# Expert-weight turning: contiguous w_nat loads, 32-column matmuls against the identity, the matching output order, and a reordered Sync and GpSimd schedule around the turn steps

A Trainium2 kernel in raw Bass, reviewed for correctness before it was run.

## The reference

~~~python
import numpy as np
import jax
import jax.numpy as jnp
def _softmax(x, axis=-1):
    return jax.nn.softmax(x, axis=axis)
def _gelu(x):
    return jax.nn.gelu(x, approximate=True)
def _silu(x):
    return jax.nn.silu(x)
def _sigmoid(x):
    return jax.nn.sigmoid(x)
def _layernorm(x, axis=-1, eps=1e-05):
    m = jnp.mean(x, axis=axis, keepdims=True)
    v = jnp.var(x, axis=axis, keepdims=True)
    return (x - m) / jnp.sqrt(v + eps)
def _scatter_add(tgt, idx, src, axis=0):
    return tgt.at[idx].add(src)
def _segment_sum(src, seg, n):
    return jax.ops.segment_sum(src, seg, n)
kernel_name = 'mk_xattn_ffn_d1_seqx_r4_a34fef'
def setup_inputs(seed: int=0):
    np.random.seed(seed)
    _w = jnp.asarray
    def _rec_inputs():
        import jax
        import jax.numpy as jnp
        _rk = jax.random.key(seed)
        x = -0.0002928 + 1 * jax.random.normal(jax.random.fold_in(_rk, 1), (16, 112, 256), jnp.float32)
        _lenS = 112 - jax.random.randint(jax.random.fold_in(_rk, 7), (16,), 0, max(1, 112 // 4) + 1, jnp.int32)
        _lenS2 = 375 - jax.random.randint(jax.random.fold_in(_rk, 8), (16,), 0, max(1, 375 // 4) + 1, jnp.int32)
        _ctx_1024P = jax.random.normal(jax.random.fold_in(_rk, 11), (16, 16, 256), jnp.float32)
        _ctx_1024c = jax.random.dirichlet(jax.random.fold_in(_rk, 511), 0.3 * jnp.ones((16,), jnp.float32), (16, 375))
        _ctx_1024t = jnp.einsum('bsk,bkd->bsd', _ctx_1024c, _ctx_1024P)
        _ctx_1024t = _ctx_1024t * jax.lax.rsqrt(jnp.mean(jnp.square(_ctx_1024t)) + 1e-12) * 0.953939
        ctx_1024 = -1.39393e-06 + 0.999914 * (_ctx_1024t + 0.3 * jax.random.normal(jax.random.fold_in(_rk, 611), (16, 375, 256), jnp.float32))
        return (x, ctx_1024)
    x, ctx_1024 = _rec_inputs()
    def _L0_xattn_setup():
        import jax, jax.numpy as jnp
        import numpy as np
        EMBED_DIM = 256
        NUM_HEADS = 16
        HEAD_DIM = EMBED_DIM // NUM_HEADS
        SCALE = HEAD_DIM ** (-0.5)
        key = jax.random.key(seed)
        ks = jax.random.split(key, 8)
        B, Nq, Nkv, C = (2, 512, 512, EMBED_DIM)
        s = C ** (-0.5)
        return {'q': jax.random.normal(ks[0], (B, Nq, C), dtype=jnp.float32), 'kv': jax.random.normal(ks[1], (B, Nkv, C), dtype=jnp.float32), 'w_q': jax.random.normal(ks[2], (C, C), dtype=jnp.float32) * s, 'b_q': jnp.zeros((C,), dtype=jnp.float32), 'w_kv': jax.random.normal(ks[3], (C, 2 * C), dtype=jnp.float32) * s, 'b_kv': jnp.zeros((2 * C,), dtype=jnp.float32), 'w_out': jax.random.normal(ks[4], (C, C), dtype=jnp.float32) * s, 'b_out': jnp.zeros((C,), dtype=jnp.float32)}
    _L0_xattn_all = _L0_xattn_setup()
    _L0_xattn_in = {k: v for k, v in _L0_xattn_all.items() if k in ('w_q', 'b_q', 'w_kv', 'b_kv', 'w_out', 'b_out')}
    del _L0_xattn_all
    def _L0_ffn_setup():
        import jax, jax.numpy as jnp
        import numpy as np
        H = 256
        DFF = 1024
        E = 8
        B = 8
        S = 128
        INIT_LAMBDA = 0.2
        key = jax.random.key(seed)
        ks = jax.random.split(key, 9)
        hidden_states = jax.random.normal(ks[0], (S, B, H), dtype=jnp.float32)
        gW1 = 0.01 * jax.random.normal(ks[1], (H, H), dtype=jnp.float32)
        gb1 = jnp.zeros((H,), dtype=jnp.float32)
        gW2 = 0.01 * jax.random.normal(ks[2], (E, H), dtype=jnp.float32)
        gb2 = jnp.full((E,), INIT_LAMBDA, dtype=jnp.float32)
        sc1 = 1.0 / np.sqrt(H)
        sc2 = 1.0 / np.sqrt(DFF)
        eW1 = sc1 * jax.random.normal(ks[3], (E, DFF, H), dtype=jnp.float32)
        eb1 = sc1 * jax.random.normal(ks[4], (E, DFF), dtype=jnp.float32)
        eW2 = sc2 * jax.random.normal(ks[5], (E, H, DFF), dtype=jnp.float32)
        eb2 = sc2 * jax.random.normal(ks[6], (E, H), dtype=jnp.float32)
        return {'hidden_states': hidden_states, 'gW1': gW1, 'gb1': gb1, 'gW2': gW2, 'gb2': gb2, 'eW1': eW1, 'eb1': eb1, 'eW2': eW2, 'eb2': eb2}
    _L0_ffn_all = _L0_ffn_setup()
    _L0_ffn_in = {k: v for k, v in _L0_ffn_all.items() if k in ('gW1', 'gb1', 'gW2', 'gb2', 'eW1', 'eb1', 'eW2', 'eb2')}
    del _L0_ffn_all
    return {'x': x, 'ctx_1024': ctx_1024, 'L0_xattn_w_q': _L0_xattn_in['w_q'], 'L0_xattn_b_q': _L0_xattn_in['b_q'], 'L0_xattn_w_kv': _L0_xattn_in['w_kv'], 'L0_xattn_b_kv': _L0_xattn_in['b_kv'], 'L0_xattn_w_out': _L0_xattn_in['w_out'], 'L0_xattn_b_out': _L0_xattn_in['b_out'], 'L0_ffn_gW1': _L0_ffn_in['gW1'], 'L0_ffn_gb1': _L0_ffn_in['gb1'], 'L0_ffn_gW2': _L0_ffn_in['gW2'], 'L0_ffn_gb2': _L0_ffn_in['gb2'], 'L0_ffn_eW1': _L0_ffn_in['eW1'], 'L0_ffn_eb1': _L0_ffn_in['eb1'], 'L0_ffn_eW2': _L0_ffn_in['eW2'], 'L0_ffn_eb2': _L0_ffn_in['eb2']}
def reference(x, ctx_1024, L0_xattn_w_q, L0_xattn_b_q, L0_xattn_w_kv, L0_xattn_b_kv, L0_xattn_w_out, L0_xattn_b_out, L0_ffn_gW1, L0_ffn_gb1, L0_ffn_gW2, L0_ffn_gb2, L0_ffn_eW1, L0_ffn_eb1, L0_ffn_eW2, L0_ffn_eb2):
    import jax
    import jax.numpy as jnp
    def _L0_xattn_ref(q, kv, w_q, b_q, w_kv, b_kv, w_out, b_out):
        import jax, jax.numpy as jnp
        import numpy as np
        EMBED_DIM = 256
        NUM_HEADS = 16
        HEAD_DIM = EMBED_DIM // NUM_HEADS
        SCALE = HEAD_DIM ** (-0.5)
        B, Nq, C = q.shape
        _, Nkv, _ = kv.shape
        H, D = (NUM_HEADS, HEAD_DIM)
        qp = (q @ w_q + b_q).reshape(B, Nq, H, D).transpose(0, 2, 1, 3)
        kvp = (kv @ w_kv + b_kv).reshape(B, Nkv, 2, H, D).transpose(2, 0, 3, 1, 4)
        kp, vp = (kvp[0], kvp[1])
        attn = jnp.einsum('bhqd,bhkd->bhqk', qp, kp) * SCALE
        attn = jax.nn.softmax(attn, axis=-1)
        out = jnp.einsum('bhqk,bhkd->bhqd', attn, vp)
        out = out.transpose(0, 2, 1, 3).reshape(B, Nq, C)
        return out @ w_out + b_out
    def _L0_ffn_ref(hidden_states, gW1, gb1, gW2, gb2, eW1, eb1, eW2, eb2):
        import jax, jax.numpy as jnp
        import numpy as np
        H = 256
        DFF = 1024
        E = 8
        B = 8
        S = 128
        INIT_LAMBDA = 0.2
        x = jnp.transpose(hidden_states, (1, 0, 2))
        h = jax.nn.relu(jnp.einsum('bsh,oh->bso', x, gW1) + gb1)
        gate = jnp.einsum('bsh,eh->bse', h, gW2) + gb2
        g = gate.mean(axis=1)
        W1 = jnp.einsum('be,eoi->boi', g, eW1)
        b1 = g @ eb1
        W2 = jnp.einsum('be,eoi->boi', g, eW2)
        b2 = g @ eb2
        y = jax.nn.relu(jnp.einsum('bsi,boi->bso', x, W1) + b1[:, None, :])
        y = jnp.einsum('bsi,boi->bso', y, W2) + b2[:, None, :]
        return jnp.transpose(y, (1, 0, 2))
    x = x + _L0_xattn_ref(_layernorm(x, axis=-1), ctx_1024, L0_xattn_w_q, L0_xattn_b_q, L0_xattn_w_kv, L0_xattn_b_kv, L0_xattn_w_out, L0_xattn_b_out)
    x = x + _L0_ffn_ref(_layernorm(x, axis=-1), L0_ffn_gW1, L0_ffn_gb1, L0_ffn_gW2, L0_ffn_gb2, L0_ffn_eW1, L0_ffn_eb1, L0_ffn_eW2, L0_ffn_eb2)
    return x
_drawn_inputs = setup_inputs
def setup_inputs(seed=0):
    import zlib
    import numpy as np
    out = dict(_drawn_inputs(seed))
    spreads = {'L0_xattn_b_q': (0.0, 0.417),
     'L0_xattn_b_kv': (0.0, 0.1),
     'L0_xattn_b_out': (0.0, 0.1),
     'L0_ffn_gb1': (0.0, 0.661),
     'L0_ffn_gb2': (0.20000000298023224, 0.2)}
    factors = {'L0_ffn_gW1': 8.0, 'L0_ffn_eb1': 4.924, 'L0_ffn_eb2': 3.748}
    for name, (base, spread) in spreads.items():
        noise = np.random.default_rng([zlib.crc32(name.encode()), seed]).standard_normal(out[name].shape)
        drawn = base * np.exp(spread * noise) if base else spread * noise
        out[name] = jnp.asarray(drawn.astype(out[name].dtype))
    for name, factor in factors.items():
        out[name] = (out[name] * factor).astype(out[name].dtype)
    return out
~~~

## The kernel before

This version passed the check below.

Parts that the change does not touch are left out, as marked.

~~~python
from contextlib import ExitStack
import concourse.bass as bass
from concourse import mybir
F32 = mybir.dt.float32
F32R = mybir.dt.float32r
BF16 = mybir.dt.bfloat16
I32 = mybir.dt.int32
ALU = mybir.AluOpType
ACT = mybir.ActivationFunctionType
AX_X = mybir.AxisListType.X
P = 128
B, NQ, C = 16, 112, 256
NKV = 375
KVE = NKV + 1
KVP = 384
CH = KVP // P
CHROWS = [P, P, NKV - 2 * P]
H, D = 16, 16
HH = H // 2
HQ = H // 4
SCALE = float(D) ** -0.5
EPS = 1e-5
MAGIC = 0x5EF759DF
ROOT_STEPS = 3
ROOTS = 3
ROOT_OPS = 1 + 4 * ROOT_STEPS
T = B * NQ
DFF, E = 1024, 8
IT = C // P
OT = DFF // P
GB = 4
NG = B // GB
GW = GB * NQ
VW = 2 * D
PAIRS = NQ // 2
GRP = PAIRS // 4
CHUNKS = 4 * OT
HALVES = 16
PRODUCTS = 6
SLOTS = 8
TILE = E * SLOTS
UNIT_FROM = [0, 4, 7, 11, GRP]
UNITS = len(UNIT_FROM) - 1
QROWS = 6 * D
SROWS = QROWS + 2
# ... lines 46 to 66 left out
FIRST_STEP, LOOP_STEP, LOOPS, LAST_STEP = -1, 2, 5, 17
EARLY = 3
# ... lines 69 to 80 left out
def build(nc, x, ctx_t, wq, wk, wv, wo, bo, gw1, small, gb2, w1, eb, w2, out):
    with ExitStack() as stack:
        def psum(name, shape, dt=F32):
            return stack.enter_context(nc.psum_tensor(name, shape, dt))
        def sem(name):
            return stack.enter_context(nc.semaphore(name))
# ... lines 87 to 100 left out
        KEEP = 4736
        at_keep = (nc.sbuf_usable_end - KEEP) // 64 * 64
        keep = Region(at_keep, nc.sbuf_usable_end)
        ident = keep.take("ident", [P, P], F32)
        ident_b = keep.take("ident_b", [P, P], BF16)
        ident_e = keep.take("ident_e", [E, E], F32)
# ... lines 107 to 114 left out
        gate_parts = keep.take("gate_parts", [E, 3, NQ], BF16)
        max_rows = keep.take("max_rows", [D, 2, NQ], BF16)
        stats = keep.take("stats", [NQ, 6], F32)
        mean_var = keep.take("mean_var", [NQ, B, 2], F32)
        half_var = keep.take("half_var", [NQ, B], F32)
        magic = keep.take("magic", [NQ, B], I32)
        one_half = keep.take("one_half", [NQ, B], F32)
        half_bits = keep.take("half_bits", [NQ, B], I32)
        root_tmp = keep.take("root_tmp", [NQ, B], F32)
        rstd = keep.take("rstd", [NQ, B], F32)
        maxima = keep.take("maxima", [NQ, 2, H], F32)
        max_parts = keep.take("max_parts", [NQ, 2, 2, HH], BF16)
        recip = keep.take("recip", [NQ, H], F32)
        lasting = Region(start, at_keep)
        ring = lasting.take("ring", [P, P // 2, P], BF16)
        w_nat = lasting.take("w_nat", [P, 2, E, P // 2], F32)
        w_split = lasting.take("w_split", [P, 3, 8, P], BF16)
        w_rest = lasting.take("w_rest", [P, 8, P], F32)
        spread = lasting.take("spread", [P, NQ], BF16)
        spread_wide = lasting.take("spread_wide", [P, GRP, 4, 2, B], BF16)
        eb_ring = lasting.take("eb_ring", [P, DFF + C], BF16)
        xt = lasting.take("xt", [P, IT, PAIRS, 3, B], F32)
        at_ffn = lasting.at
        ffn = Region(at_ffn, at_keep)
        y = ffn.take("y", [P, GRP, C], F32)
        z = ffn.take("z", [P, GRP, P], F32)
        ht = ffn.take("ht", [P, PAIRS, 3, B], F32)
        wb = [ffn.take(f"wb{n}", [P, NQ, P], F32) for n in range(2)]
        pre = Region(start, at_ffn)
        xq = pre.take("xq", [NQ, 2, GB, C], F32)
        xqt_high = pre.take("xqt_high", [P, 2, IT, GW], F32R)
# ... lines 146 to 180 left out
        g_relu = gate.take("g_relu", [P, 2, GW], F32)
        h_sums = gate.take("h_sums", [P, 2, NG, NQ], F32)
        biases = Region(start, start + size([P, P // 2, P], BF16))
        eb_rest = biases.take("eb_rest", [E, DFF + C], F32)
        eb_parts = biases.take("eb_parts", [E, 3, DFF + C], BF16)
        q_parts = [nc.alloc_sbuf_tensor_at("q_parts0", [P, 3, GB, 2, NQ], BF16, offset=at_probs), q_parts1, q_parts2,
                   nc.alloc_sbuf_tensor_at("q_parts3", [P, 3, GB, 2, NQ], BF16, offset=start)]
        assert size([P, 3, GB, 2, NQ], BF16) <= size([NQ, 2, GB, C], F32)
        WQ, WK, WV, WO, GW1 = range(5)
        k_dram = nc.dram_tensor("k_dram", [2, 3, D, H * KVP], BF16, kind="Internal").ap()
        q_dram = nc.dram_tensor("q_dram", [B, 3, D, H * NQ], BF16, kind="Internal").ap()
        xmid_dram = nc.dram_tensor("xmid_dram", [T, C], F32, kind="Internal").ap()
        split_dram = nc.dram_tensor("split_dram", [CHUNKS, 3, P, 8 * P], BF16, kind="Internal").ap()
        banks = psum("banks", [P, 8, 512])
        ps_max = [banks[:, 0:2, :], banks[:, 2:4, :]]
        ps_max_t = banks[0:D, 2, 384:448].bitcast(BF16)[:, 0:NQ]
        ps_sc = banks[:, 4:6, :]
        ps_qt = [banks[:, 0:2, :], banks[:, 2:4, :]]
        ps_q = banks[:, 4:6, :]
        ps_o = banks[:, 6, :]
        ps_w = banks[:, 7, :]
        ps_xt = banks[:, 7, C:C + 2 * NQ]
        x_loaded = [sem(f"x_loaded{g}") for g in range(NG)]
        w_loaded = [sem(f"w_loaded{n}") for n in range(5)]
        small_loaded, late_loaded = sem("small_loaded"), sem("late_loaded")
        ones_set, zero_set, ident_set = sem("ones_set"), sem("zero_set"), sem("ident_set")
        minus_set = sem("minus_set")
        stack_set, pad_set = sem("stack_set"), sem("pad_set")
        w_high_done = sem("w_high_done")
        w_low_done = [sem(f"w_low_done{n}") for n in range(5)]
# ... lines 211 to 247 left out
        out_stored = sem("out_stored")
        def three(pe, out_ap, left, right, tiles, stop_last=True):
            n = 0
            for a, b in ((0, 0), (0, 1), (1, 0)):
# ... lines 252 to 254 left out
            return last
        def queries_stored(eng, g):
            if g == 0:
                eng.wait_ge(q_first_stored, 16)
            eng.wait_ge(q_stored[g], 16 * (GB - 1 if g == 0 else GB))
        GATE_STEP = B - 1
        GATE_BANKS = [0, 1, 2, 3, 0, 1, 2, 3]
        ORDER = [("in", 0, 0), ("in", 0, 1)]
# ... lines 263 to 265 left out
        OUTS_UPTO = [sum(kind == "out" for kind, _, _ in ORDER[:m]) for m in range(CHUNKS + 1)]
        SEVEN = (1, 3, 5, 7, 9, 11, 13)
        def on_dve(half):
            n, q = half // HALVES, half % HALVES
            if n == 0:
                return q in (1, 3, 6, 9, 11, 14)
            return q % 2 == 1 if first_half(n - 1) else q in SEVEN
        def dve_halves(half):
            return sum(on_dve(k) for k in range(half + 1))
        def act_halves(half):
            return half + 1 - dve_halves(half)
        TURN_AHEAD = TURN_EARLY = 3
        TURN_STEP = B - TURN_EARLY
        PRODUCT_PARTS = (0, 0, 0, 1, 1, 2)
# ... lines 280 to 285 left out
        def period(n, form, turn, hidden, value):
# ... lines 287 to 289 left out
            def values(start, end):
                for g in range(start, end):
                    value(n, g)
            turn(n + TURN_AHEAD, 0)
            turn(n + TURN_AHEAD, 1)
            both(0)
            if not hidden_before(n):
# ... lines 297 to 325 left out
        UNIT, TAKEN = {}, []
# ... lines 327 to 351 left out
            eng.wait_ge(unit_mm, sum(who != "turn" for who, count in TAKEN[:v + 1]))
        def unit_taken(eng, v):
            if v < 0:
                return
            who, count = TAKEN[v]
            eng.wait_ge({"act": unit_act, "dve": unit_dve, "turn": turn_copied}[who], count)
        def turn_bank(m, w):
            return 7 if m < TURN_EARLY else 6 + turn_unit(m, w) % 2
        def groups(u):
            return slice(UNIT_FROM[u], UNIT_FROM[u + 1]), P * (UNIT_FROM[u + 1] - UNIT_FROM[u])
        def form_bank(half):
            return 2 * (half % 3)
        def formed(bank):
            return banks[:, bank:bank + 2, 0:4 * NQ].rearrange("p t (r b) -> p b t r", r=4)
        def outputs_of(n, q):
            return wb[n % 2][:].rearrange("p b (k t) -> p b k t", k=2)[:, :, :, 4 * q:4 * q + 4]
        block = stack.enter_context(nc.Block())
        @block.sync
        def _(sp):
            def load_x(g):
                sp.dma_start(x_all[:, GB * g:GB * g + GB, :],
                             x[GB * g:GB * g + GB].rearrange("b q c -> q b c")).then_inc(x_loaded[g], 16)
            def load_w(n, w):
                sp.dma_start(w_f32[:, n], w).then_inc(w_loaded[n], 16)
            def load_context(b):
                if not b.exists:
                    return
                need(sp, c_high_done, b.times(1, -1))
                need(sp, c_low_done, b.times(1, -1))
                dram = ctx_t[:, b.times(1), :, :] if b.i is None else ctx_t[:, bass.ds(b.times(1), 1), :, :]
                sp.dma_start(c_raw[:, b.slot, :, 0:NKV], dram).then_inc(c_loaded[b.slot], 16)
            def load_queries(b, h):
                if b.i is None and b.c < NG:
                    sp.wait_ge(q_first_stored, 16)
                    if b.c > 0:
                        queries_stored(sp, 0)
                elif b.i is not None and h == 0:
                    queries_stored(sp, 2)
                    queries_stored(sp, 3)
                need(sp, sc_mm, b.times(12, -24 + 6 * (h + 1)))
                cols = slice(h * HH * NQ, (h + 1) * HH * NQ)
                q = q_dram[b.times(1)] if b.i is None else q_dram[bass.ds(b.times(1), 1)].rearrange("a p d t -> (a p) d t")
                for row, part, reps in ((0, 0, 3), (3 * D, 1, 2), (5 * D, 2, 1)):
                    src = q[part:part + 1, :, cols].to_broadcast([reps, D, HH * NQ])
                    sp.dma_start(q_stack[row:row + reps * D, b.slot, cols], src).then_inc(stack_loaded[b.slot][h], 16)
            def load_keys(b, h):
                need(sp, k_stored, b.times(16, 16))
# ... lines 399 to 431 left out
            sp.wait_ge(minus_set, 1)
            sp.dma_start(k_stack[QROWS:SROWS].rearrange("p s h t -> p (s h t)"), minus_ones[:]).then_inc(stack_set, 16)
            load_w(WO, wo)
            sp.dma_start(bo_row[:], bo.to_broadcast([NQ, C])).then_inc(late_loaded, 16)
# ... lines 436 to 452 left out
            for load in (load_queries, load_keys):
                load(Batch(1), 1)
            def step(s):
                if s.i is None and s.c == FIRST_STEP:
                    return
                if (s + -2).exists:
                    b = s + -2
                    need(sp, xmid_done, b.times(1, 1))
                    dst = xmid_dram.rearrange("(b q) c -> b q c", q=NQ)
                    dst = dst[b.times(1)] if b.i is None else dst[bass.ds(b.times(1), 1)].rearrange("a q c -> (a q) c")
                    sp.dma_start(dst, x_mid[:, b.slot, :]).then_inc(xmid_stored[b.slot], 16)
                b = s + 1
                if b.exists_from(2):
                    load_queries(b, 1)
                    load_keys(b, 1)
                if s.exists_from(1):
                    load_maxima(s, 1)
                load_context(s + 4)
                if s.i is None and s.c == 1:
                    store_queries(2, (2, 3), q_stored[2])
                b = s + 2
                if b.exists:
                    store_keys(b)
                    load_queries(b, 0)
                if (s + 1).exists:
                    load_maxima(s + 1, 0)
                if s.i is None and s.c == 0:
                    store_queries(1, (3,), q_stored[1])
                if s.i is None and s.c == 1:
                    store_queries(3, (0,), q_stored[3])
                if b.exists:
                    load_keys(b, 0)
                if s.i is None and s.c == 0:
                    store_queries(2, (0, 1), q_stored[2])
                if s.i is None and s.c == 1:
                    store_queries(3, range(1, GB), q_stored[3])
                    queries_stored(sp, 1)
                if s.i is None and s.c == TURN_STEP - 1:
                    sp.wait_ge(q_mm, 2 * NG)
                    sp.dma_start(eb_rest[:], eb).then_inc(eb_loaded, 16)
                    load_natural(0)
                if s.i is None and s.c == TURN_STEP:
                    sp.wait_ge(eb_cut, 4)
                    sp.wait_ge(eb_zeroed, 1)
                    for n, piece in enumerate(PRODUCT_PARTS):
                        sp.dma_start(eb_ring[n:TILE:SLOTS], eb_parts[:, piece]).then_inc(eb_ready, 16)
                if s.i is None and s.c == TURN_STEP + 1:
                    load_natural(1)
                    store_split(0)
                if s.i is None and s.c == TURN_STEP + 2:
                    load_natural(2)
                    load_ring(0, 0)
                    load_ring(0, 1)
                    store_split(1)
                if s.i is None and s.c == TURN_STEP + 3:
                    load_natural(3)
            def load_natural(m):
                if not turns_alive(m):
                    return
                need(sp, turn_mm, 2 * m)
                kind, i, a = ORDER[m]
                for t in range(2):
                    cols = slice(P // 2 * t, P // 2 * t + P // 2)
                    if kind == "in":
                        src = w1.rearrange("(e s) p k n -> p e s k n", s=2)[:, :, i // 4, a,
                                                                           P * (i % 4):P * (i % 4) + P]
                        sp.dma_start(w_nat[:, t], src[:, :, cols]).then_inc(nat_loaded, 16)
                        continue
                    src = w2.rearrange("(e c) p k n -> p e c k n", c=OT // 2)[:, :, i // 2, i % 2, :]
                    for part in range(2):
                        half = src.rearrange("p e (j n) -> p e j n", j=2)[:, :, part, P * a:P * a + P]
                        sp.dma_start(w_nat[:, t].rearrange("p (e j) n -> p e j n", j=2)[:, :, part],
                                     half[:, :, cols]).then_inc(nat_loaded, 16)
            def store_split(m):
                if turns_alive(m):
                    sp.wait_ge(turn_low, m + 1)
                    sp.dma_start(split_dram[m].rearrange("c p f -> p c f"),
                                 w_split[:].rearrange("p c q i -> p c (q i)")).then_inc(turn_stored, 16)
            def load_ring(m, part):
                if turns_alive(m):
                    sp.wait_ge(turn_stored, 16 * (m + 1))
                    need(sp, form_mm, HALVES * (m - 1) + HALVES // 2 * (part + 1))
                    if m == 0:
                        sp.wait_ge(ring_zeroed, 1)
                    for n, piece in enumerate(PRODUCT_PARTS):
                        src = split_dram[m, piece].rearrange("(r k) f -> r k f", r=2 * E)
                        sp.dma_start(ring[n:P:SLOTS, 32 * part:32 * part + 32, :].rearrange("p s i -> p (s i)"),
                                     src[:, 4 * part:4 * part + 4, :]).then_inc(ring_loaded[part], 16)
            steps(sp, step)
            load_ring(1, 0)
            load_ring(1, 1)
            store_split(2)
            for slot in range(2):
                sp.wait_ge(xmid_stored[slot], 16 * B // 2)
            sp.wait_ge(xt_mm, B)
            mids = xmid_dram.rearrange("(s h j g) c -> h j s g c", h=2, j=4, g=GRP)
            for j in range(4):
                for h in range(2):
                    at = 32 * j + B * h
                    sp.dma_start(y[at:at + B], mids[h, j]).then_inc(y_loaded, 16)
            outs = out.rearrange("(s h j g) c -> h j s g c", h=2, j=4, g=GRP)
            for n in range(CHUNKS):
                load_ring(n + 2, 0)
                load_natural(n + TURN_AHEAD + 1)
                store_split(n + TURN_AHEAD)
                load_ring(n + 2, 1)
                if n == CHUNKS - 1:
                    unit_taken(sp, value_unit(n - 1, UNITS - 1))
                    for j in range(4):
                        for h in range(2):
                            at = 32 * j + B * h
                            sp.dma_start(outs[h, j][:, :, 0:P], y[at:at + B, :, 0:P]).then_inc(out_stored, 16)
            for u in range(UNITS):
                unit_taken(sp, value_unit(CHUNKS - 1, u))
                g, _ = groups(u)
                for j in range(4):
                    for h in range(2):
                        at = 32 * j + B * h
                        sp.dma_start(outs[h, j][:, g, P:C], y[at:at + B, g, P:C]).then_inc(out_stored, 16)
            sp.wait_ge(out_stored, 16 * 8 * (UNITS + 1))
        @block.gpsimd
        def _(pool):
            pool.memset(c_raw[:, :, :, NKV:KVE], 0.0).then_inc(pad_set, 1)
            pool.memset(ident[:], 0.0).then_inc(zero_set, 1)
            pool.memset(ident_b[:], 0.0).then_inc(zero_set, 1)
            pool.memset(ident_e[:], 0.0).then_inc(zero_set, 1)
            pool.wait_ge(zero_set, 3)
            for m, n in ((ident, P), (ident_b, P), (ident_e, E)):
                pool.affine_select(out=m[:], in_=m[:], compare_op=ALU.not_equal, fill=1.0, base=0,
                                   pattern=[[-1, n]], channel_multiplier=1).then_inc(ident_set, 1)
# ... lines 583 to 585 left out
            pool.wait_ge(pick_set, 2)
            for part, prods in enumerate(((0, 3, 5), (1, 4), (2,))):
                for n in prods:
                    for t in range(2):
                        pool.tensor_copy(pick[:, part, t, :, n], ident_eb[:]).then_inc(pick_set, 1)
            pool.memset(magic[:], MAGIC)
            pool.memset(one_half[:], 1.5).then_inc(root_set, 1)
# ... lines 593 to 596 left out
            def inverse_root(start, end, before):
                n = slice(start, end)
                y, t = rstd[:, n], root_tmp[:, n]
                pool.tensor_tensor(y.bitcast(I32), magic[:, n], half_bits[:, n], ALU.subtract).then_inc(root_done, 1)
                for k in range(ROOT_STEPS):
                    pool.wait_ge(root_done, before + (4 * k + 1))
# ... lines 603 to 605 left out
                    pool.wait_ge(root_done, before + (4 * k + 3))
                    pool.tensor_tensor(t, one_half[:, n], t, ALU.subtract).then_inc(root_done, 1)
                    pool.wait_ge(root_done, before + (4 * k + 4))
                    pool.tensor_tensor(y, y, t, ALU.mult).then_inc(root_done, 1)
            def key_rest(b):
                need(pool, k1_done, b.times(1, 1))
                pool.tensor_tensor(k_rest[:], k_f32[:], k_parts[:, 0, :, 0:KVE], ALU.subtract).then_inc(kr_done, 1)
            def key_third(b):
                need(pool, k2_done, b.times(1, 1))
                pool.tensor_tensor(k_parts[:, 2, :, 0:KVE], k_rest[:], k_parts[:, 1, :, 0:KVE], ALU.subtract)\
                    .then_inc(k3_done, 1)
            def context_low(b):
                need(pool, c_high_done, b.times(1, 1))
                pool.tensor_tensor(c_low[:, b.slot], c_raw[:, b.slot], c_high[:, b.slot], ALU.subtract)\
                    .then_inc(c_low_done, 1)
            def query_rest(g):
                pool.wait_ge(q_evac, 2 * (g + 1))
                need(pool, q3_done, g)
                pool.tensor_tensor(q_rest[:], q_f32[:, g % 2], q_parts[g][:, 0], ALU.subtract).then_inc(qr_done, 1)
            pool.wait_ge(bits_halved, 1)
            inverse_root(0, GB, 0)
# ... lines 627 to 634 left out
            key_third(Batch(0))
            for g in range(1, NG):
                if g == NG - 1:
                    context_low(Batch(2))
                query_rest(g)
            def step(s):
                b = s + 2
                if b.exists_from(1):
                    key_rest(b)
                    key_third(b)
                if s.i is None and s.c == FIRST_STEP:
                    context_low(Batch(3))
                b = s + -1
                if b.exists:
                    if b.i is None and b.c == 0:
                        pool.wait_ge(bias_done, 1)
                    need(pool, xmid_done, b.times(1, 0))
                    src = x_all[:, b.times(1), :] if b.i is None else x_all[:, bass.ds(b.times(1), 1), :]
                    pool.tensor_tensor(x_bias[:], src, bias_row[:], ALU.add).then_inc(xb_done, 1)
                b = s + 3
                if b.exists_from(EARLY + 1):
                    context_low(b)
                b = s + -1
                if b.exists:
                    need(pool, bits_halved, b.times(1, 1) + ROOTS)
                    inverse_root(0, 1, b.times(ROOT_OPS) + ROOT_OPS * ROOTS)
                if s.i is None and s.c == TURN_STEP - 1:
                    for g in range(NG):
                        queries_stored(pool, g)
                    pool.wait_ge(stack_set, 16)
                    pool.memset(eb_ring[:], 0.0).then_inc(eb_zeroed, 1)
                    pool.wait_ge(eb_loaded, 16)
                    pool.tensor_copy(eb_parts[:, 0], eb_rest[:]).then_inc(eb_cut, 1)
                    pool.wait_ge(eb_cut, 1)
                    pool.tensor_tensor(eb_rest[:], eb_rest[:], eb_parts[:, 0], ALU.subtract).then_inc(eb_cut, 1)
                    pool.wait_ge(eb_cut, 2)
                    pool.tensor_copy(eb_parts[:, 1], eb_rest[:]).then_inc(eb_cut, 1)
                    pool.wait_ge(eb_cut, 3)
                    pool.tensor_tensor(eb_parts[:, 2], eb_rest[:], eb_parts[:, 1], ALU.subtract).then_inc(eb_cut, 1)
                if s.i is None and s.c == TURN_STEP:
                    split(0)
                if s.i is None and s.c == TURN_STEP + 1:
                    pool.wait_ge(eb_ready, 16 * PRODUCTS)
                    pool.memset(ring[:].rearrange("p s i -> p (s i)").bitcast(F32), 0.0).then_inc(ring_zeroed, 1)
                    split(1)
            def split(m):
                if turns_alive(m):
                    pool.wait_ge(turn_copied, 2 * m + 2)
                    need(pool, turn_stored, 16 * m)
                    pool.tensor_copy(w_split[:, 0], w_rest[:]).then_inc(turn_high, 1)
                    pool.wait_ge(turn_high, m + 1)
                    pool.tensor_tensor(w_rest[:], w_rest[:], w_split[:, 0], ALU.subtract).then_inc(turn_rest, 1)
                    pool.wait_ge(turn_rest, m + 1)
                    pool.tensor_copy(w_split[:, 1], w_rest[:]).then_inc(turn_mid, 1)
                    pool.wait_ge(turn_mid, m + 1)
                    pool.tensor_tensor(w_split[:, 2], w_rest[:], w_split[:, 1], ALU.subtract).then_inc(turn_low, 1)
            steps(pool, step)
            pool.wait_ge(xt_done, B)
            pool.memset(xt[:, :, :, 1, :], 0.0).then_inc(pads_set, 1)
            split(2)
            pool.wait_ge(spread_done, 1)
            for h in range(2):
                gates = spread[:, PAIRS * h:PAIRS * h + PAIRS].rearrange("e (j g) -> e g j", j=4)
                pool.tensor_copy(spread_wide[:, :, :, h, :], gates.unsqueeze(3).to_broadcast([P, GRP, 4, B]))\
                    .then_inc(wide_done, 1)
            pool.memset(ht[:, :, 1, :], 0.0).then_inc(pads_set, 1)
            for n in range(CHUNKS):
                split(n + TURN_AHEAD)
        @block.scalar
        def _(act):
            def weight_high(n):
                act.wait_ge(w_loaded[n], 16)
                act.activation(w_high[:, n], w_f32[:, n], ACT.Copy).then_inc(w_high_done, 1)
            def query_high(g):
                act.wait_ge(q_tr, g + 1)
# ... lines 710 to 723 left out
            def exp(b, u):
                if not b.exists:
                    return
                if b.i is None and b.c == 0 and u == 0:
                    queries_stored(act, 0)
                need(act, sc_mm, b.times(12, u + 1))
                need(act, pv_mm, b.times(4, -4 + u // CH + 1))
# ... lines 731 to 758 left out
            def gate_hidden(n):
                m = n % 2
                act.wait_ge(g_mm, n + 1)
                need(act, g_part, n - 1)
                act.activation(g_relu[:, m, :], banks[:, GATE_BANKS[n], 0:GW], ACT.Relu, bias=gb1_sb[:, m:m + 1])\
                    .then_inc(g_relu_done, 1)
            def first_step():
# ... lines 766 to 789 left out
            def turned(m, w):
                if turns_alive(m):
                    act.wait_ge(turn_mm, 2 * m + w + 1)
                    need(act, turn_low, m)
                    act.activation(w_rest[:, 4 * w:4 * w + 4, :].rearrange("p q i -> p (q i)"),
                                   banks[:, turn_bank(m, w), :], ACT.Copy).then_inc(turn_copied, 1)
            def output_evac(b):
                need(act, pv_mm, b.times(4, 4))
# ... lines 798 to 894 left out
            def taken_by_act(n, q):
                half = HALVES * n + q
                if n >= CHUNKS or on_dve(half):
                    return
                act.wait_ge(form_mm, half + 1)
                if n >= 2:
                    unit_ready(act, value_unit(n - 2, UNITS - 1))
# ... lines 902 to 925 left out
        def _(dve):
# ... lines 927 to 944 left out
            def query_norm(g):
                dve.wait_ge(root_done, ROOT_OPS * min(g + 1, ROOTS))
                need(dve, q_tr, g - 1)
                for j in range(GB):
                    b = GB * g + j
                    dve.tensor_scalar(xq[:, g % 2, j, :], x_all[:, b, :], mean_var[:, b, 0:1],
                                      rstd[:, b:b + 1], ALU.subtract, ALU.mult).then_inc(q_norm, 1)
            def query_low(g):
                dve.wait_ge(q_xhigh, g + 1)
# ... lines 954 to 962 left out
            def weight_low(n):
                dve.wait_ge(w_high_done, n + 1)
                dve.tensor_tensor(w_low[:, n], w_f32[:, n], w_high[:, n], ALU.subtract).then_inc(w_low_done[n], 1)
            def key_second(b):
                need(dve, kr_done, b.times(1, 1))
# ... lines 968 to 978 left out
            def max_second(b, h):
                if b.exists:
                    need(dve, m1_done, b.times(2, h + 1))
                    dve.tensor_tensor(max_parts[:, h, 1, :], maxima[:, b.slot, HH * h:HH * h + HH],
                                      max_parts[:, h, 0, :], ALU.subtract).then_inc(m2_done, 1)
            def gate_sum(n):
                g, m = n // 2, n % 2
# ... lines 986 to 988 left out
            def step(s):
# ... lines 990 to 994 left out
                if old.exists:
                    need(dve, root_done, old.times(ROOT_OPS, ROOT_OPS) + ROOT_OPS * ROOTS)
                    dve.tensor_scalar(x_norm[:], x_mid[:, old.slot, :], mean_var[:, 0, 0:1], rstd[:, 0:1],
                                      ALU.subtract, ALU.mult).then_inc(xn_done, 1)
                if nxt.exists_from(1):
                    reduce_max(nxt, 0)
# ... lines 1001 to 1019 left out
                if last.exists:
                    need(dve, ot_high_done, last.times(1, 1))
                    dve.tensor_tensor(ot_low[:], ps_w[:, 0:2 * NQ].rearrange("p (a t) -> p a t", a=2), ot_high[:],
                                      ALU.subtract).then_inc(ot_low_done, 1)
                reduce_max(nxt, 4)
                if last.exists:
# ... lines 1026 to 1075 left out
            def taken_by_dve(n, q):
                half = HALVES * n + q
                if n >= CHUNKS or not on_dve(half):
                    return
                dve.wait_ge(form_mm, half + 1)
                if n >= 2:
                    unit_ready(dve, value_unit(n - 2, UNITS - 1))
# ... lines 1083 to 1109 left out
            dve.wait_ge(part_done, 1)
            dve.tensor_tensor(gate_rest[:], gate_t[:], gate_parts[:, 0], ALU.subtract).then_inc(part_done, 1)
            dve.wait_ge(part_done, 2)
            dve.tensor_copy(gate_parts[:, 1], gate_rest[:]).then_inc(part_done, 1)
            dve.wait_ge(part_done, 3)
            dve.tensor_tensor(gate_parts[:, 2], gate_rest[:], gate_parts[:, 1], ALU.subtract).then_inc(part_done, 1)
            dve.wait_ge(spread_mm, 1)
            dve.tensor_copy(spread[:], banks[:, 6, 0:NQ]).then_inc(spread_done, 1)
            for q in range(HALVES):
                taken_by_dve(0, q)
# ... lines 1120 to 1122 left out
        def _(pe):
# ... lines 1124 to 1223 left out
            def output_back(b):
# ... lines 1225 to 1229 left out
                for k in range(IT):
                    last = pe.transpose(ps_w[:, k * NQ:(k + 1) * NQ],
                                        o_norm[:, HH * k:HH * k + HH, :].rearrange("p h d -> p (h d)"),
                                        ident[0:NQ, 0:NQ])
                last.then_inc(ot_mm, 1)
            def output_project(b):
# ... lines 1236 to 1241 left out
            def token_transpose(b):
# ... lines 1243 to 1245 left out
                for k in range(IT):
                    last = pe.transpose(ps_xt[:, k * NQ:(k + 1) * NQ], x_norm[:, P * k:P * k + P], ident[0:NQ, 0:NQ])
                last.then_inc(xt_mm, 1)
            def gate_hidden(n):
# ... lines 1250 to 1253 left out
                for k in range(IT):
                    last = pe.matmul(banks[:, GATE_BANKS[n], 0:GW].rearrange("p (h r b) -> p h r b", h=2, b=GB),
                                     w_f32[:, GW1, k, P * m:P * m + P],
                                     xt[:, k, :, 0:3:2, GB * g:GB * g + GB].rearrange("p r h s -> p h r s"),
# ... lines 1258 to 1297 left out
                max_scores(nxt, 5)
                max_scores(nxt, 6)
                scores(b, 11)
                max_scores(nxt, 7)
            def turn(m, w):
                if not turns_alive(m):
                    return
                if m < TURN_EARLY:
                    if w == 0:
                        pe.wait_ge(xmid_done, TURN_STEP + m)
                    else:
                        pe.wait_ge(turn_copied, 2 * m + 1)
                else:
                    unit_taken(pe, turn_unit(m, w) - 2)
                if w == 0:
                    pe.wait_ge(nat_loaded, 16 * (2 * (m + 1) + 2 * OUTS_UPTO[m + 1]))
                bank = turn_bank(m, w)
                for k in range(4):
                    q = 4 * w + k
                    last = pe.transpose(banks[:, bank, P * k:P * k + P],
                                        w_nat[:].rearrange("p t e (o q) -> p (t e o) q", q=8)[:, :, q], ident[:])
                last.then_inc(turn_mm, 1)
            def last_steps(s):
                if s.c == B:
                    last = Batch(B - 1)
                    weigh_values(last, 3)
                    output_transpose(last)
                    pe.wait_ge(turn_copied, 2 * TURN_EARLY)
                    token_transpose(last + -1)
                    output_back(last)
                    gate_hidden(0)
                    output_project(last)
                    gate_hidden(1)
                else:
                    for n in range(2, 5):
                        gate_hidden(n)
                    token_transpose(Batch(B - 1))
                    gate_hidden(5)
            def step(s):
# ... lines 1337 to 1345 left out
                if not early:
                    max_scores(nxt, 0)
                if s.i is None and s.c > TURN_STEP:
                    pe.wait_ge(turn_copied, 2 * (s.c - TURN_STEP))
                value_project(nxt, 0)
                value_project(nxt, 1)
# ... lines 1352 to 1377 left out
                key_project(new, 0)
                if s.i is None and s.c >= TURN_STEP:
                    turn(s.c - TURN_STEP, 0)
                scores(s, 9)
                weigh_values(s, 2)
# ... lines 1383 to 1385 left out
                key_project(new, 1)
                if s.i is None and s.c >= TURN_STEP:
                    turn(s.c - TURN_STEP, 1)
            query_transpose(0)
            pe.wait_ge(w_low_done[WK], 1)
# ... lines 1391 to 1406 left out
            for m in range(2):
                key_project(Batch(1), m)
                max_scores(Batch(0), m)
                if m == 0:
# ... lines 1411 to 1414 left out
                    last.then_inc(bias_mm, 1)
            pe.wait_ge(stack_set, 16)
            pe.wait_ge(q_evac, 2 * NG)
            pe.wait_ge(w_low_done[WO], 1)
            pe.wait_ge(w_loaded[GW1], 16)
# ... lines 1420 to 1432 left out
            last.then_inc(spread_mm, 1)
            def half_taken(half):
                if half >= 0:
                    if on_dve(half):
                        pe.wait_ge(form_dve, dve_halves(half))
                    else:
                        pe.wait_ge(form_act, act_halves(half))
            def form(n, q):
                if n >= CHUNKS:
# ... lines 1442 to 1508 left out
def kernel(x, ctx_1024, L0_xattn_w_q, L0_xattn_b_q, L0_xattn_w_kv, L0_xattn_b_kv, L0_xattn_w_out, L0_xattn_b_out,
# ... lines 1510 to 1537 left out
    args = {k: nc.dram_tensor(f"in_{k}", v.shape, mybir.dt.from_np(v.dtype), kind="ExternalInput").ap()
            for k, v in arrays.items()}
    out = nc.dram_tensor("out", (T, C), F32, kind="ExternalOutput").ap()
# ... lines 1541 to 1544 left out
~~~

## The change

The natural-layout weight chunk is loaded in whole 128-float rows, with one DMA for an "in" chunk and two for an "out" chunk, instead of 64-float halves. The column order changes to (k, t, q), so each turn becomes sixteen matmuls of 32 columns against the identity, and `outputs_of` places the formed weights back in natural column order. Sync issues natural loads and split stores ahead of waits that finish later, and spreads the `y` loads over the first two chunks. GpSimd zeroes the ring a step earlier, runs splits 0 and 1 and the bias split before that step's inverse root, and pulls split 2 into the attention steps.

~~~diff
--- before.py
+++ after.py
@@ -126,9 +126,9 @@
         max_parts = keep.take("max_parts", [NQ, 2, 2, HH], BF16)
         recip = keep.take("recip", [NQ, H], F32)
         lasting = Region(start, at_keep)
         ring = lasting.take("ring", [P, P // 2, P], BF16)
-        w_nat = lasting.take("w_nat", [P, 2, E, P // 2], F32)
+        w_nat = lasting.take("w_nat", [P, E, P], F32)
         w_split = lasting.take("w_split", [P, 3, 8, P], BF16)
         w_rest = lasting.take("w_rest", [P, 8, P], F32)
         spread = lasting.take("spread", [P, NQ], BF16)
         spread_wide = lasting.take("spread_wide", [P, GRP, 4, 2, B], BF16)
@@ -363,9 +363,9 @@
             return 2 * (half % 3)
         def formed(bank):
             return banks[:, bank:bank + 2, 0:4 * NQ].rearrange("p t (r b) -> p b t r", r=4)
         def outputs_of(n, q):
-            return wb[n % 2][:].rearrange("p b (k t) -> p b k t", k=2)[:, :, :, 4 * q:4 * q + 4]
+            return wb[n % 2][:].rearrange("p b (k t x r) -> p b k t x r", t=2, x=2, r=4)[:, :, q // 2, :, q % 2, :]
         block = stack.enter_context(nc.Block())
         @block.sync
         def _(sp):
             def load_x(g):
@@ -464,8 +464,10 @@
                 b = s + 1
                 if b.exists_from(2):
                     load_queries(b, 1)
                     load_keys(b, 1)
+                if s.i is None and TURN_STEP < s.c <= TURN_STEP + 3:
+                    load_natural(s.c - TURN_STEP)
                 if s.exists_from(1):
                     load_maxima(s, 1)
                 load_context(s + 4)
                 if s.i is None and s.c == 1:
@@ -496,34 +498,26 @@
                     sp.wait_ge(eb_zeroed, 1)
                     for n, piece in enumerate(PRODUCT_PARTS):
                         sp.dma_start(eb_ring[n:TILE:SLOTS], eb_parts[:, piece]).then_inc(eb_ready, 16)
                 if s.i is None and s.c == TURN_STEP + 1:
-                    load_natural(1)
                     store_split(0)
                 if s.i is None and s.c == TURN_STEP + 2:
-                    load_natural(2)
                     load_ring(0, 0)
                     load_ring(0, 1)
                     store_split(1)
-                if s.i is None and s.c == TURN_STEP + 3:
-                    load_natural(3)
             def load_natural(m):
                 if not turns_alive(m):
                     return
                 need(sp, turn_mm, 2 * m)
                 kind, i, a = ORDER[m]
-                for t in range(2):
-                    cols = slice(P // 2 * t, P // 2 * t + P // 2)
-                    if kind == "in":
-                        src = w1.rearrange("(e s) p k n -> p e s k n", s=2)[:, :, i // 4, a,
-                                                                           P * (i % 4):P * (i % 4) + P]
-                        sp.dma_start(w_nat[:, t], src[:, :, cols]).then_inc(nat_loaded, 16)
-                        continue
-                    src = w2.rearrange("(e c) p k n -> p e c k n", c=OT // 2)[:, :, i // 2, i % 2, :]
-                    for part in range(2):
-                        half = src.rearrange("p e (j n) -> p e j n", j=2)[:, :, part, P * a:P * a + P]
-                        sp.dma_start(w_nat[:, t].rearrange("p (e j) n -> p e j n", j=2)[:, :, part],
-                                     half[:, :, cols]).then_inc(nat_loaded, 16)
+                if kind == "in":
+                    src = w1.rearrange("(e s) p k n -> p e s k n", s=2)[:, :, i // 4, a, P * (i % 4):P * (i % 4) + P]
+                    sp.dma_start(w_nat[:], src).then_inc(nat_loaded, 16)
+                    return
+                src = w2.rearrange("(e c) p k n -> p e c k n", c=OT // 2)[:, :, i // 2, i % 2, :]
+                for part in range(2):
+                    half = src.rearrange("p e (j n) -> p e j n", j=2)[:, :, part, P * a:P * a + P]
+                    sp.dma_start(w_nat[:].rearrange("p (e j) n -> p e j n", j=2)[:, :, part], half).then_inc(nat_loaded, 16)
             def store_split(m):
                 if turns_alive(m):
                     sp.wait_ge(turn_low, m + 1)
                     sp.dma_start(split_dram[m].rearrange("c p f -> p c f"),
@@ -538,24 +532,27 @@
                         src = split_dram[m, piece].rearrange("(r k) f -> r k f", r=2 * E)
                         sp.dma_start(ring[n:P:SLOTS, 32 * part:32 * part + 32, :].rearrange("p s i -> p (s i)"),
                                      src[:, 4 * part:4 * part + 4, :]).then_inc(ring_loaded[part], 16)
             steps(sp, step)
+            store_split(2)
             load_ring(1, 0)
             load_ring(1, 1)
-            store_split(2)
             for slot in range(2):
                 sp.wait_ge(xmid_stored[slot], 16 * B // 2)
             sp.wait_ge(xt_mm, B)
             mids = xmid_dram.rearrange("(s h j g) c -> h j s g c", h=2, j=4, g=GRP)
-            for j in range(4):
+            def load_y(j):
                 for h in range(2):
                     at = 32 * j + B * h
                     sp.dma_start(y[at:at + B], mids[h, j]).then_inc(y_loaded, 16)
             outs = out.rearrange("(s h j g) c -> h j s g c", h=2, j=4, g=GRP)
             for n in range(CHUNKS):
+                load_natural(n + TURN_AHEAD + 1)
                 load_ring(n + 2, 0)
-                load_natural(n + TURN_AHEAD + 1)
                 store_split(n + TURN_AHEAD)
+                if n < 2:
+                    load_y(2 * n)
+                    load_y(2 * n + 1)
                 load_ring(n + 2, 1)
                 if n == CHUNKS - 1:
                     unit_taken(sp, value_unit(n - 1, UNITS - 1))
                     for j in range(4):
@@ -653,31 +650,34 @@
                     pool.tensor_tensor(x_bias[:], src, bias_row[:], ALU.add).then_inc(xb_done, 1)
                 b = s + 3
                 if b.exists_from(EARLY + 1):
                     context_low(b)
+                if s.i is None and s.c == TURN_STEP - 1:
+                    split_biases()
+                if s.i is None and s.c in (TURN_STEP + 1, TURN_STEP + 2):
+                    split(s.c - TURN_STEP - 1)
                 b = s + -1
                 if b.exists:
                     need(pool, bits_halved, b.times(1, 1) + ROOTS)
                     inverse_root(0, 1, b.times(ROOT_OPS) + ROOT_OPS * ROOTS)
-                if s.i is None and s.c == TURN_STEP - 1:
-                    for g in range(NG):
-                        queries_stored(pool, g)
-                    pool.wait_ge(stack_set, 16)
-                    pool.memset(eb_ring[:], 0.0).then_inc(eb_zeroed, 1)
-                    pool.wait_ge(eb_loaded, 16)
-                    pool.tensor_copy(eb_parts[:, 0], eb_rest[:]).then_inc(eb_cut, 1)
-                    pool.wait_ge(eb_cut, 1)
-                    pool.tensor_tensor(eb_rest[:], eb_rest[:], eb_parts[:, 0], ALU.subtract).then_inc(eb_cut, 1)
-                    pool.wait_ge(eb_cut, 2)
-                    pool.tensor_copy(eb_parts[:, 1], eb_rest[:]).then_inc(eb_cut, 1)
-                    pool.wait_ge(eb_cut, 3)
-                    pool.tensor_tensor(eb_parts[:, 2], eb_rest[:], eb_parts[:, 1], ALU.subtract).then_inc(eb_cut, 1)
                 if s.i is None and s.c == TURN_STEP:
-                    split(0)
-                if s.i is None and s.c == TURN_STEP + 1:
                     pool.wait_ge(eb_ready, 16 * PRODUCTS)
                     pool.memset(ring[:].rearrange("p s i -> p (s i)").bitcast(F32), 0.0).then_inc(ring_zeroed, 1)
-                    split(1)
+                if s.i is None and s.c == TURN_STEP + 3:
+                    split(2)
+            def split_biases():
+                for g in range(NG):
+                    queries_stored(pool, g)
+                pool.wait_ge(stack_set, 16)
+                pool.memset(eb_ring[:], 0.0).then_inc(eb_zeroed, 1)
+                pool.wait_ge(eb_loaded, 16)
+                pool.tensor_copy(eb_parts[:, 0], eb_rest[:]).then_inc(eb_cut, 1)
+                pool.wait_ge(eb_cut, 1)
+                pool.tensor_tensor(eb_rest[:], eb_rest[:], eb_parts[:, 0], ALU.subtract).then_inc(eb_cut, 1)
+                pool.wait_ge(eb_cut, 2)
+                pool.tensor_copy(eb_parts[:, 1], eb_rest[:]).then_inc(eb_cut, 1)
+                pool.wait_ge(eb_cut, 3)
+                pool.tensor_tensor(eb_parts[:, 2], eb_rest[:], eb_parts[:, 1], ALU.subtract).then_inc(eb_cut, 1)
             def split(m):
                 if turns_alive(m):
                     pool.wait_ge(turn_copied, 2 * m + 2)
                     need(pool, turn_stored, 16 * m)
@@ -690,9 +690,8 @@
                     pool.tensor_tensor(w_split[:, 2], w_rest[:], w_split[:, 1], ALU.subtract).then_inc(turn_low, 1)
             steps(pool, step)
             pool.wait_ge(xt_done, B)
             pool.memset(xt[:, :, :, 1, :], 0.0).then_inc(pads_set, 1)
-            split(2)
             pool.wait_ge(spread_done, 1)
             for h in range(2):
                 gates = spread[:, PAIRS * h:PAIRS * h + PAIRS].rearrange("e (j g) -> e g j", j=4)
                 pool.tensor_copy(spread_wide[:, :, :, h, :], gates.unsqueeze(3).to_broadcast([P, GRP, 4, B]))\
@@ -1309,14 +1308,16 @@
                         pe.wait_ge(turn_copied, 2 * m + 1)
                 else:
                     unit_taken(pe, turn_unit(m, w) - 2)
                 if w == 0:
-                    pe.wait_ge(nat_loaded, 16 * (2 * (m + 1) + 2 * OUTS_UPTO[m + 1]))
+                    pe.wait_ge(nat_loaded, 16 * (m + 1 + OUTS_UPTO[m + 1]))
                 bank = turn_bank(m, w)
                 for k in range(4):
                     q = 4 * w + k
-                    last = pe.transpose(banks[:, bank, P * k:P * k + P],
-                                        w_nat[:].rearrange("p t e (o q) -> p (t e o) q", q=8)[:, :, q], ident[:])
+                    for c in range(4):
+                        left = w_nat[:].rearrange("p e (k t q) -> p t q (e k)", t=2, q=8)[:, c // 2, q]
+                        last = pe.matmul(banks[32 * c:32 * c + 32, bank, P * k:P * k + P],
+                                         left[:, 32 * (c % 2):32 * (c % 2) + 32], ident[:], start=True, stop=True)
                 last.then_inc(turn_mm, 1)
             def last_steps(s):
                 if s.c == B:
                     last = Batch(B - 1)
~~~

## The check

The check is the build for the chip, then a run in the instruction-level simulator with its race detector on. The run must end, and the outputs must be finite and agree with the reference within bounds. The ways it can end:

A. it passes
B. a data race: two accesses to the same memory (SBUF, PSUM or DRAM) that nothing orders, a PSUM bank conflict among them
C. a semaphore race: a wait that different increments can meet, or an increment or clear that is not ordered with a wait and can change what the wait sees
D. deadlock or hang: instructions wait on each other for ever, whether the build finds the cycle, the simulator stops, or the run times out
E. NaN or inf turns up in an output or on the way
F. wrong values: finite, but they differ from the reference by more than the check allows
G. a read of memory that was never written or still holds another tile's data, or an access out of bounds
H. the build refuses the kernel: no space, an operand or instruction that the hardware rules do not allow, or a check of the builder such as low-precision accumulation
I. the chip stops the program with an error

## The review, before the run

**Index mapping.** This is the main value risk.
- The new view `"p e (k t q) -> p t q (e k)"` has strides e=128, k=16, t=8, q=1. Since 8·16=128, `(e k)` merges to 64 elements of step 16.
- Block c takes t=c//2 and columns 32·(c%2), and writes partitions 32c. PSUM partition is therefore 64t+8e+k, holding natural column 16k+8t+q.
- `load_ring` reads rows `(r k)` with r=16, so r=8t+e. It lands at ring partition 64t+8e+slot and index s=8k+q, with its code unchanged.
- Half q' covers s=4q'+r, so k=q'//2 and q=4(q'%2)+r. The column is 16(q'//2)+8t+4(q'%2)+r.
- `"p b (k t x r)"` with `[:, :, q // 2, :, q % 2, :]` gives exactly that, with shape [P, NQ, 2, 4] to match `formed`. `wb` stays in natural order, so bias columns and consumers are unaffected.
- "Out" chunks keep expert order `(e j)`.

**Matmul in place of transpose.**
- `left.T @ ident` is the same product in fp32, multiplied by 1.0 and 0.0. The sixteen writes fill all 128 partitions and 512 columns that `turned` reads.
- Each `start=True` clears written bits in its bank and quadrant, not data, as the Trainium skill's PSUM page states. Nothing accumulates here, so earlier columns survive.
- Output at partition 96 with M=32 is legal. The 32j token layout of `y` suggests the value matmuls already use it.
- `turn_mm` still rises once per turn, on the last matmul, and PE completes in order.

**`nat_loaded`.** An "in" load adds 16 and an "out" load adds 32. The wait `16 * (m + 1 + OUTS_UPTO[m + 1])` is the exact total through chunk m. `need(sp, turn_mm, 2 * m)` keeps load m+1 from starting early, so neither reuse nor a mixed count is possible. `w_nat` stays 4096 bytes per partition.

**Ring zeroing at step 13.** The ring overlays `eb_rest`, `eb_parts` and `q_parts3`. The memset still waits for `eb_ready` at 96. Those DMAs followed `eb_cut` ≥ 4, and the `eb_rest` load followed `q_mm`. GpSimd itself waited for all query stores at step 12. `load_ring(0, ...)` waits for `ring_zeroed`.

**Deadlock, step by step.**
- Step 12: `split_biases` now precedes root 11 and waits for `eb_loaded`, the tail of Sync step 12. That tail needs keys 14 (`key_third`, earlier in GpSimd's step), scores of batch 12 and maxima of batch 13. Root 11 is first needed for `x_norm` of batch 11, in step 13.
- Step 14: split 0 follows `x_bias` of batch 13, which `turn(1, 0)` needs through `xmid_done` ≥ 14. It needs `turn_copied` ≥ 2, from turn 0. `turn(1, 1)` needs `turned(1, 0)`, hence split 0. There is no cycle.
- Step 15: split 1 needs `turn_stored` ≥ 16, from Sync step 14. `load_natural(2)` needs `turn_mm` ≥ 4, from PE step 14. It delays `load_maxima(15, 1)`, which only scores of step 15 use.
- Step 16: split 2 needs `turn_copied` ≥ 6 and `turn_stored` ≥ 32, and comes after root 15. `store_split(2)` before `load_ring(1, ...)` drops a needless wait on `form_mm`.
- Chunk loop: `load_natural(n + 4)` waits for turn n+3, which opens period n. `load_ring(n + 2, 0)` waits for form n+1, which appears to run later in that period.

**Least trusted: the `y` loads.** They now follow `load_ring(2, 0)` (`form_mm` ≥ 24) and `load_ring(3, 0)` (`form_mm` ≥ 40), so the last pair is issued during period 1. A `y_loaded` wait at the top of an engine's chunk loop would hang. `ORDER` opens with at least two "in" chunks, which should leave `y` untouched, so a wait at first use falls in period 2 or later. The eight increments are intact. The waiting line is not shown.

A 2%, wait: the odds follow. A 88%, B 2%, C 1%, D 4%, E 0.5%, F 2%, G 0.5%, H 2%, I 0%.

Forecast: A

## The result

The version passed the check. It also gave the right result on a Trainium2 chip.

## Which parts matter

Each of these was run through the same check:

- the change without its part at lines 507 to 544 (from `if s.i is None and s.c == TURN_STEP + 3:`) of the kernel before: was refused by the build ("AssertionError: in_.size() = 65536, out.size() = 16384 in_.shape = (128, 8, 64), out.shape = (128, 128) /   line 541, in _: steps(sp, step) /   line 76, in steps: step(Batch(s))")
- the change without its part at lines 657 to 679 (from `b = s + -1`) of the kernel before: deadlocked ("DeadlockException: Deadlock detected! / simulate(): machine quiescent with 46 timeline(s) still parked — deadlock: /   core 0 I-1784: parked on SemWait { wait: SyncWait { sync_type: semaphore, id: 209, ant_name: Some("turn_copied"), wait_mode: sem_ge_imm, wait_value: Some(8), wait_reg: None }, receive_overhead_ns: 8 }")
- the change without its part at lines 694 to 1318 (from `split(2)`) of the kernel before: was refused by the build ("ValueError: Input dims and shape must have the same length. input_dims = [["p"], ["t"], ["e"], ["o", "q"]], input_shape = [128, 8, 128] /   line 1420, in _: steps(pe, step) /   line 76, in steps: step(Batch(s))")

## Why

The run passed with the race detector on, and the result was also right on a chip. So the question is what holds the risky places together.

**Index mapping.** The view `"p e (k t q) -> p t q (e k)"` sends natural column 16k+8t+q to PSUM partition 64t+8e+k. Block c covers partitions 32c to 32c+31, with t=c//2. `load_ring` splits rows as `(r k)`, so r is 8t+e and ring index s is 8k+q.

Half q' covers s=4q'+r. Its column is therefore 16(q'//2)+8t+4(q'%2)+r, which is what `[:, :, q // 2, :, q % 2, :]` selects. Keeping the old `outputs_of` would have put columns at 64t+s and given finite wrong values (not run).

**The old and new layouts cannot be mixed.** Without the load part, the build refuses the old 64-column source, (128, 8, 64), against a (128, 128) slice of the new tile. Without the part that holds the turn, the old four-axis `rearrange` fails on [128, 8, 128]. Both are shape refusals, so they say nothing about order or timing.

**`nat_loaded`.** An "in" load adds 16 and an "out" load adds 32, so `16 * (m + 1 + OUTS_UPTO[m + 1])` is the exact total. `need(sp, turn_mm, 2 * m)` holds the next load until both turns of the previous chunk are done. With the old wait, the first turn would ask for 32 while only 16 arrive. `load_natural(1)` would itself wait for that turn, so neither could go on (not run).

**The split schedule.** `split(2)` leaves the tail and enters step `TURN_STEP + 3`, which is 16. These two edits lie in different parts. Leaving out only the step part removes `split(2)` altogether: the old steps call splits 0 and 1, and the tail call is gone.

In code order, GpSimd then finishes its steps and reaches `split(n + TURN_AHEAD)` with n=0. There m=3, and it waits for `turn_copied` ≥ 2·3+2 = 8. ScalarE, after copying turn 2, reaches `turned(3, 0)`, whose `need(act, turn_low, m)` asks for 3.

Only two splits ever raise `turn_low`, so ScalarE stays there and `turn_copied` stays at 6. This fits the reported wait for 8. The report shows one of 46 parked timelines and names no engine. A PE wait through `unit_taken`, whose counts are left out, could show the same value.

In the passing version `split(2)` needs `turn_copied` ≥ 6 and `turn_stored` ≥ 32. The second comes from `store_split(1)` in Sync step 15, ahead of Sync step 16, and the run ended, so no wait leads back to it.

**Ring zeroing.** The memset of `ring` covers `eb_rest` and `eb_parts`. It stays behind `pool.wait_ge(eb_ready, 16 * PRODUCTS)`, and `load_ring` of chunk 0 waits for `ring_zeroed`. Without the first wait, the memset could overwrite `eb_parts` while the DMAs into `eb_ring` read it (not run).

**The `y` loads.** They still follow the `xmid_stored` and `xt_mm` waits. The loads for j = 0 and 1 now come behind `load_ring(2, 0)`, which needs `form_mm` ≥ 24, and those for j = 2 and 3 behind `load_ring(3, 0)`, which needs ≥ 40. The pass shows that the unseen `y_loaded` wait sits late enough.

**Not settled.** No run isolates the moved `y` loads, the early ring zeroing, the new place of `split_biases` or the order of `store_split(2)`. No timing is shown either, so whether the change is faster is open.

## On a chip

This version also gave the right result on a Trainium2 chip, so the pass was borne out there; how many runs that was, and at what speed, is not shown. The Trainium skill's PSUM page says that different column tiles may write one bank at the same time and that a `first_mm` flag clears bits, not data, which supports the sixteen 32-partition writes per turn. Whether other engine timings could expose an ordering that the simulator run did not reach is answered by nothing shown.

## The review in hindsight

The forecast was right. Two steps decided it: carrying the column order through PSUM partition, ring index and `outputs_of` to one formula, and walking steps 12 to 16 engine by engine with semaphore values.

It named the `y` loads as the least trusted place and inferred from `ORDER` that their first use falls late enough. The pass agrees, though no run tests that point alone.

There are two small flaws. The odds line opens with "A 2%, wait: the odds follow." and then gives 88%, so its first figure is noise. The step-16 paragraph checks what `split(2)` waits for, but never counts that `split(2)` is still called exactly once. That count spans two parts of the change, an insertion in the step and a deletion in the tail, and the deadlocked run, where the count was zero, is consistent with the kernel depending on it.

## What to carry to other kernels

When a change moves a call between two places in an engine's program, count its calls over the whole program as well as its waits. Here, restoring the old step code alone left `split(2)` uncalled, and the kernel deadlocked. When a tile's layout changes, look at its allocation, its load and every view of it together: the two mixed versions run here were refused because the shapes disagreed. A permutation that keeps the shapes gets no such refusal, so derive the index formula from load to final store.
